# A change to a kernel

A Trainium2 kernel in raw Bass. Each change is traced through the code before it is run; then its result is given, and at the end why.

## The inputs

From the reference program:

~~~python
kernel_name = 'mk_sandwich_d1_jaxref_r4_f5bb2b'
~~~

The reference program's inputs, by name, type and shape:

~~~text
L0_attn_x: float32 [8, 512, 256]
L0_attn_Wqk_t: float32 [256, 256]
L0_attn_Wv_t: float32 [256, 256]
L0_attn_Wo_t: float32 [256, 256]
L0_attn_tau_t: float32 [16, 1, 1]
L0_attn_Wqk_c: float32 [256, 256]
L0_attn_Wv_c: float32 [256, 256]
L0_attn_Wo_c: float32 [256, 256]
L0_attn_tau_c: float32 [8, 1, 1]
L0_attn_ln1_w: float32 [256]
L0_attn_ln1_b: float32 [256]
L0_attn_ln2_w: float32 [256]
L0_attn_ln2_b: float32 [256]
L0_attn_gamma1: float32 [256]
L0_attn_gamma2: float32 [256]
L0_ffn_w_router: float32 [256, 8]
L0_ffn_w1: float32 [8, 256, 1024]
L0_ffn_b1: float32 [8, 1024]
L0_ffn_w2: float32 [8, 1024, 256]
L0_ffn_b2: float32 [8, 256]
~~~

## The kernel

This version passes the check below. Parts that the changes do not touch are left out, as marked.

~~~python
import collections
import math
import struct
from contextlib import ExitStack
import numpy as np
import concourse.bass as bass
from concourse import mybir
B, N, D = 8, 512, 256
H, DH = 16, 16
CH, CDH = 8, 32
NE, HID = 8, 1024
EPS = 1e-5
P = 128
C = N // P
KC = D // P
TOK = B * N
SUB = 256
HALVES = SUB // P
SUBTILES = (2 * TOK + NE * (SUB - 1)) // SUB
PAIRS = 2 * TOK // (2 * SUB)
SINGLES = SUBTILES - 2 * PAIRS
NUNITS = PAIRS + SINGLES
BEGUN = -(-(2 * N * (B - 2) - NE * (2 * SUB - 1)) // (2 * SUB))
LEFT_PAIRS = PAIRS - BEGUN
LEFT = SUBTILES - 2 * BEGUN
BLOCKS = HALVES * SUBTILES
STEPS_E = TOK // SUB
VE = 2 * NE
ROW = D + 4
W1ROW = (D + 1) * HID // P
W2ROW = HID * D // P + D
GROUPS = H // 4
SETS = 2 * GROUPS
UNITS = 4 * SETS
KA = 102
PRE_USES, POST_USES, LATE_USES = 7, 18, 4
# ... lines 37 to 43 stand in the diff
                      ("iota8", 4 * NE), ("region", 4 * NE), ("token", B * C), ("steps", NE * STEPS_E),
                      ("before", VE * VE), ("regions", VE), ("expert_steps", VE), ("unit", LEFT),
                      ("offset", LEFT), ("single", 3 * SINGLES), ("lane", 1), ("lanes", 2 * HALVES),
                      ("dump", BLOCKS)]:
    CONST[_name] = (_at, _width)
    _at += _width
NCONST = _at
VEC = {}
_at = 0
for _name, _width in [("gamma1", D), ("gamma2", D), ("tau_t", H), ("tau_c", 2), ("ln1_w", KC), ("ln1_b", KC),
                      ("ln2_w", KC), ("ln2_b", KC), ("router", KC * NE)]:
    VEC[_name] = (_at, _width)
# ... lines 56 to 62 stand in the diff
           11: ['top'], 13: ['prefix', 'begin']}
STEPS = [name for at in (EARLY_AT, PRE_AT, POST_AT, LATE_AT) for names in at.values() for name in names] + ['tables']
TAIL_AT = {0: [('chan', B - 2)], 2: [('chan_add', B - 2)], 4: [('chan_stats', B - 2)], 7: [('chan_norm', B - 2)],
           9: [('z3t0', B - 2), ('residual', B - 1)], 10: [('z3t1', B - 2)], 11: [('logits', B - 2)], 12: [('soft', B - 2)],
           13: [('top', B - 2)], 16: [('prefix', B - 2)],
           17: [('untok0', B - 1)], 18: [('untok1', B - 1)], 20: [('ontok', B - 1)], 22: [('proj', B - 1)], 25: [('z2', B - 1)],
           26: [('x2t', B - 1)], 28: [('qkc', B - 1)], 30: [('gram', B - 1)], 32: [('dist', B - 1)], 33: [('soft_c', B - 1)],
           36: [('mix', B - 1)], 38: [('weff', B - 1)], 40: [('chan', B - 1)], 42: [('chan_add', B - 1)], 43: [('chan_stats', B - 1)],
           45: [('chan_norm', B - 1)], 47: [('z3t0', B - 1)], 48: [('z3t1', B - 1)], 49: [('logits', B - 1)], 50: [('soft', B - 1)],
           51: [('top', B - 1)], 55: [('prefix', B - 1)], 58: [('tables', B - 1)]}
def schedule(eng, own):
    do = dict.fromkeys(STEPS + ["att", "att_end", "unit0", "drain0", "unit1", "drain1"], lambda *_: None)
    do.update(own)
    def body(b, par, att=True, early=False, pre=False, post=False, late=False, first=False):
        for pos in range(2 * SETS):
            if att:
                do["att"](b, par, pos, first)
            for flag, at, of, of_par in ((post, POST_AT, b - 1, 1 - par), (late, LATE_AT, b - 2, par), (early, EARLY_AT, b + 2, par),
                                         (pre, PRE_AT, b + 1, 1 - par)):
                for name in at.get(pos, []):
                    if flag:
                        do[name](of, of_par)
            if att:
                do["att_end"](b, par, pos, first)
    body(-2, 0, att=False, early=True)
    body(-1, 1, att=False, early=True, pre=True)
    body(0, 0, early=True, pre=True, first=True)
    body(1, 1, early=True, pre=True, post=True)
    with eng.Fori(0, B // 2 - 2) as lap:
# ... lines 92 to 98 left out
def tail(own):
    do = dict.fromkeys(STEPS, lambda *_: None)
# ... lines 101 to 105 left out
def at_least(eng, sem, value):
    if not isinstance(value, int) or value > 0:
        eng.wait_ge(sem, value)
def wait_alone(eng, sem, value, spare):
    eng.wait_ge(sem, value)
    eng.sem_inc(spare, 1)
class Chain:
    def __init__(self, eng, sem, per):
        self.eng, self.sem, self.per, self.n, self.b = eng, sem, per, 0, 0
# ... lines 115 to 120 left out
    def wait(self, spare=None):
        self.eng.wait_ge(self.sem, self.b * self.per + self.n)
        if spare is not None:
            self.eng.sem_inc(spare, 1)
def program(nc, x, weights, vecs, consts, experts1, experts2, out):
# ... lines 126 to 129 left out
    qs = nc.dram_tensor("q_parts", (KC, 3, DH, H // KC, N), bf16, kind="Internal").ap()
    ns = nc.dram_tensor("norm_parts", (3, H, N), bf16, kind="Internal").ap()
# ... lines 132 to 134 left out
    with outer:
# ... lines 136 to 139 left out
        sb, _, sem = make(outer)
        alone = sem("alone")
# ... lines 142 to 152 left out
        def stats(v, chain, src, st, mv, var, signal):
            v.sem_inc(alone, 1)
            for c in range(C):
                chain.did(v.bn_stats(st[:, c, :], src(c)))
            chain.wait(alone)
# ... lines 158 to 162 left out
        sb, pb, sem = make(outer)
# ... lines 164 to 166 left out
        OT = sb("OT", [P, GROUPS, N], f32)
# ... lines 168 to 205 left out
        sb, pb, _ = make(mix)
# ... lines 207 to 211 left out
        QP = sb("QP", [P, KC, 3, N], bf16)
        SQ = sb("SQ", [P, KC, N], f32)
        NF = sb("NF", [H, 2, N], f32)
        NP = sb("NP", [H, 3, N], bf16)
        ZERO = sb("ZERO", [P, C * ROW], f32)
        OPA = sb("OPA", [KA, 2, 8 * N], bf16)
        OPB = sb("OPB", [KA, 2, 8 * N], bf16)
        VA = sb("VA", [P, 2, C, H, 32], f32)
        E = sb("E", [P, 2, 4, 2, N], f32)
        PS = pb("PS", [P, 2, 2, N], f32)
        PO = pb("PO", [P, N], f32)
        PA = pb("PA", [P, N], f32)
        wqk, wv, wo, wqkc, wvt, woc = ([(WA, i) for i in range(2)] + [(WB, i) for i in range(4)])
        def mat(w, k, cols=slice(0, D)):
            tile, i = w
            return tile[:, i, k, cols]
        def vec(name):
            a, w = VEC[name]
            return VV[:, a:a + w]
        x_loaded, v_loaded, w_loaded, x_rest = sem("x_loaded"), sem("v_loaded"), sem("w_loaded"), sem("x_rest")
        setup_done, setup_pool, early_links = sem("setup_done"), sem("setup_pool"), sem("early_links")
        pre_links, post_links = sem("pre_links"), sem("post_links")
        z1_ready, rs_ready = sem("z1_ready"), sem("rs_ready")
        qf_ready, sq_ready, qp_ready, np_ready = sem("qf_ready"), sem("sq_ready"), sem("qp_ready"), sem("np_ready")
        pre_full, pre_free = sem("pre_full"), sem("pre_free")
        post_full = sem("post_full")
# ... lines 238 to 244 stand in the diff
        qc_ready, dg_ready, l_ready, lx_ready, at_ready = (sem("qc_ready"), sem("dg_ready"), sem("l_ready"),
                                                          sem("lx_ready"), sem("at_ready"))
        mb_ready, we_ready, z3_ready, z3t_ready = sem("mb_ready"), sem("we_ready"), sem("z3_ready"), sem("z3t_ready")
        lg_ready, pr_ready, oh_ready, slot_ready = sem("lg_ready"), sem("pr_ready"), sem("oh_ready"), sem("slot_ready")
        table_links = sem("table_links")
        rows_clear, x1_ready, x1_links = sem("rows_clear"), sem("x1_ready"), sem("x1_links")
        half_ready = sem("half_ready")
        sent, rows_free, x1_added = sem("sent"), sem("rows_free"), sem("x1_added")
        var1_ready, root1_ready = sem("var1_ready"), sem("root1_ready")
        var2_ready, root2_ready = sem("var2_ready"), sem("root2_ready")
        var3_ready, root3_ready = sem("var3_ready"), sem("root3_ready")
        begun_ready, tables_ready = sem("begun_ready"), sem("tables_ready")
        w_rest = sem("w_rest")
        post = Chain(None, post_links, STATS + C + 9)
        ends = Chain(None, end_links, 2 * STATS + C)
        late = Chain(None, late_links, 3 * C + 15)
        def emptied(eng, b, j):
            eng.wait_ge(post_free[j % 2], BANK * b + j // 2 + 2)
# ... lines 263 to 278 stand in the diff
                pe.wait_ge(pre_free, PRE_USES * B)
            else:
                pe.wait_ge(pre_free, PRE_USES * (b + BEHIND) + 5)
        def late_bank(b):
            return PB[:, 0, :] if isinstance(b, int) and b >= B - 2 else PA[:, :]
        def bank(b, j):
            if isinstance(b, int) and b == 0 and j in (1, 2):
                return PB[:, j - 1, :]
            return PA[:, :]
        def sync_program(sp):
            xv = x.rearrange("(b p c) e -> b p c e", p=P, c=C)
            sp.dma_start(X[:, 0:C, :], xv[0]).then_inc(x_loaded, 16)
            sp.dma_start(VV[:, :], vecs).then_inc(v_loaded, 16)
            sp.dma_start(KT[:, :], consts).then_inc(v_loaded, 16)
            wview = weights.rearrange("p (w k n) -> p w k n", w=6, k=KC)
            sp.dma_start(WA[:, :, :, :], wview[:, 0:2]).then_inc(w_loaded, 16)
            sp.dma_start(WB[:, :, :, :], wview[:, 2:6]).then_inc(w_rest, 16)
            for b in range(1, B):
                sp.dma_start(X[:, C * b:C * b + C, :], xv[b]).then_inc(x_rest, 16)
            sp.wait_ge(setup_pool, 6)
            def store(b, m):
                wait_alone(sp, qp_ready, KC * b + m + 1, alone)
# ... lines 301 to 317 stand in the diff
                             ZERO[:, :].unsqueeze(1).to_broadcast([P, NE, C * ROW])).then_inc(rows_clear, 16)
            def att(b, par, pos, first):
                if pos == 0:
                    load(b, 1)
                if pos == 9:
                    clear(b)
# ... lines 324 to 331 stand in the diff
        def gpsimd_program(pool):
            g = nc.gpsimd
            two_ones = struct.unpack("<f", struct.pack("<I", 0x3F803F80))[0]
            pool.sem_inc(rows_free, 1)
            g.memset(HALF[:, :, :], -0.5).then_inc(half_ready, 1)
            pool.wait_ge(half_ready, 1)
            g.memset(OPA[6 * DH:KA, :, :].bitcast(f32), two_ones).then_inc(setup_pool, 1)
            pool.wait_ge(setup_pool, 1)
            g.memset(AT[:, :, :], 0.0).then_inc(setup_pool, 1)
            g.memset(ZERO[:, :], 0.0).then_inc(setup_pool, 1)
            g.memset(COUNT[:, :, :], 0.0).then_inc(setup_pool, 1)
            def rest_of_setup():
                pool.wait_ge(z1_ready, 1)
                pool.wait_ge(setup_pool, 4)
                g.memset(OPB[6 * DH:KA, :, :].bitcast(f32), two_ones).then_inc(setup_pool, 1)
                pool.wait_ge(setup_pool, 5)
                g.memset(VA[:, :, :, :, :], 1.0).then_inc(setup_pool, 1)
            do = {}
            def qk(m):
                def step(b, par):
                    pool.wait_ge(qf_ready, KC * b + m + 1)
                    g.tensor_tensor(SQ[:, m, :], QF[:, m, :], QF[:, m, :], ALU.mult).then_inc(sq_ready, 1)
                return step
            do["qk0"], do["qk1"] = qk(0), qk(1)
            def residual(b, par):
                at_least(pool, x1_added, b)
                mus, rss = SM2[:, 4, :], SM2[:, 5, :]
# ... lines 359 to 368 left out
            def prefix(b, par):
                pool.wait_ge(rows_clear, 16 * (b + 1))
                wait_alone(pool, slot_ready, b + 1, alone)
# ... lines 372 to 378 left out
            def norm1(b, par):
                if isinstance(b, int) and b == 0:
                    pool.wait_ge(setup_pool, 4)
                pool.wait_ge(var1_ready, b + 1)
                g.tensor_tensor(SM[:, 3, :, :], SM[:, 0, :, :], HALF[:, 0:2, :], ALU.pow).then_inc(root1_ready, 1)
                if isinstance(b, int) and b == 0:
# ... lines 385 to 394 left out
                end_root(b, 0)
            do["chan"] = chan
            def chan_stats(b, par):
                end_root(b, 1)
            do["chan_stats"] = chan_stats
            return do
        def scalar_program(act):
            a = nc.scalar
            act.wait_ge(half_ready, 1)
            a.activation(WARM[:, :], HALF[:, 0, :], ACT.Exp)
            act.wait_ge(v_loaded, 32)
            do = {}
            def take(b, j):
                act.wait_ge(pre_full, PRE_USES * b + j + 1)
            def takep(b, j):
                act.wait_ge(post_full, POST_USES * b + j + 1)
                return PB[:, j % 2, :]
            def affine(dst, src, w, bias):
                return a.activation(dst, src, ACT.Identity, scale=w, bias=bias)
            def xt(k):
                def step(b, par):
                    take(b, k)
                    affine(XT[:, k, :], bank(b, k), vec("ln1_w")[:, k:k + 1], vec("ln1_b")[:, k:k + 1]).then_inc(pre_free, 1)
                return step
            do["xt0"], do["xt1"] = xt(0), xt(1)
            def qk(m):
                def step(b, par):
# ... lines 422 to 428 stand in the diff
            do["qk0"], do["qk1"] = qk(0), qk(1)
            def vv(i):
                def step(b, par):
                    take(b, 5 + i)
                    at_least(act, pv_done, SETS * (b - 1))
                    if isinstance(b, int) and b == 0:
# ... lines 435 to 448 stand in the diff
            do["ontok"] = ontok
            def x2t(b, par):
                for k in range(KC):
                    affine(X2T[:, k, :], takep(b, 8 + k), vec("ln2_w")[:, k:k + 1], vec("ln2_b")[:, k:k + 1]
                           ).then_inc(post_free[k], 1)
            do["x2t"] = x2t
            def qkc(b, par):
                for i in range(2):
                    a.copy(QC[:, 2 * i:2 * i + 2, :], takep(b, 10 + i).rearrange("p (c e) -> p c e", c=2)
                           ).then_inc(post_free[i], 1)
            do["qkc"] = qkc
            def mixc(b, par):
                a.copy(MB[:, :, :], takep(b, 14).rearrange("p (k e) -> p k e", k=2)).then_inc(post_free[0], 1)
            do["mix"] = mixc
            def weff(b, par):
                a.copy(WE[:, :, :], takep(b, 15).rearrange("p (k e) -> p k e", k=2)).then_inc(post_free[1], 1)
            do["weff"] = weff
            def z3t(k):
                def step(b, par):
                    act.wait_ge(late_full, LATE_USES * b + k + 1)
                    a.copy(Z3T[:, k, :], late_bank(b)).then_inc(late_free, 1)
                return step
            do["z3t0"], do["z3t1"] = z3t(0), z3t(1)
            def att(b, par, pos, first):
                s = pos // 2
                if first and pos == 0:
                    act.wait_ge(setup_done, 1)
                if pos % 2 == 0:
                    at_least(act, pv_done, SETS * b + s - 1)
                for i in range(2):
                    h = 2 * (pos % 2) + i
                    u = 4 * s + h
                    act.wait_ge(s_full, UNITS * b + u + 1)
# ... lines 482 to 484 left out
            def evacuate(b, g):
                act.wait_ge(pv_done, SETS * b + 2 * g + 2)
                if g == 0:
                    at_least(act, post_full, POST_USES * (b - 1) + C)
                a.copy(OT[:, g, :], PO[:, :]).then_inc(po_read, 1)
            def att_end(b, par, pos, first):
                if pos % 4 == 1:
                    if pos > 1:
                        evacuate(b, pos // 4 - 1)
                    elif not first:
                        evacuate(b - 1, GROUPS - 1)
            do["att_end"] = att_end
            do["drain1"] = lambda b, par: evacuate(b, GROUPS - 1)
# ... lines 498 to 508 left out
        def vector_program(dve):
            v = nc.vector
            post.eng = ends.eng = late.eng = dve
            for i in range(2):
                dve.sem_inc(post_free[i], 1)
            def scales():
# ... lines 515 to 523 left out
                dve.wait_ge(setup_pool, 6)
            early = Chain(dve, early_links, 2 * C + 2)
            pre = Chain(dve, pre_links, 2 * KC + 3)
            def take(b, j):
                dve.wait_ge(pre_full, PRE_USES * b + j + 1)
# ... lines 529 to 534 left out
            def norm1(b, par):
                early.at(b)
                if isinstance(b, int) and b == 0:
                    dve.wait_ge(x_loaded, 16)
                if isinstance(b, int) and b == 1:
                    dve.wait_ge(x_rest, 16 * (B - 1))
                var = SM[:, 0, :, :]
                dve.sem_inc(alone, 1)
                for c in range(C):
                    early.did(v.bn_stats(ST[:, c, :], X[:, ds(C * b + c, 1), :].rearrange("p a e -> p (a e)")))
                early.wait(alone)
# ... lines 546 to 551 left out
                early.wait()
            do["norm1"] = norm1
            def z1(b, par):
                r = SM[:, 3, :, :]
                dve.wait_ge(root1_ready, b + 1)
                at_least(dve, pre_full, PRE_USES * (b - 1) + 2)
                for c in range(C):
                    i = v.tensor_scalar(Z1[:, c:c + 1, :], xs(b, c), MV[:, c, 0:1], r[:, 1, c:c + 1],
                                        ALU.subtract, ALU.mult)
                i.then_inc(z1_ready, 1)
                v.tensor_copy(RS[:, ds(C * b, C)], r[:, 0, :]).then_inc(rs_ready, 1)
                if isinstance(b, int) and b == 0:
                    scales()
            do["z1"] = z1
            def qk(m):
                def step(b, par):
                    if m == 0:
                        pre.at(b)
                    dve.wait_ge(pre_free, PRE_USES * b + 3 + m)
                    pre.did(v.tensor_tensor(QR[:, m, :], QF[:, m, :], QP[:, m, 0, :], ALU.subtract))
                    pre.wait()
                    pre.did(v.tensor_copy(QP[:, m, 1, :], QR[:, m, :]))
                    pre.wait()
                    v.tensor_tensor(QP[:, m, 2, :], QR[:, m, :], QP[:, m, 1, :], ALU.subtract).then_inc(qp_ready, 1)
                return step
            do["split0"], do["split1"] = qk(0), qk(1)
            def sq(b, par):
# ... lines 579 to 584 stand in the diff
                pre.wait()
                pre.did(v.tensor_copy(NP[:, 1, :], NF[:, 1, :]))
                pre.wait()
                v.tensor_tensor(NP[:, 2, :], NF[:, 1, :], NP[:, 1, :], ALU.subtract).then_inc(np_ready, 1)
            do["sq"] = sq
            def untok(half):
                def step(b, par):
                    if half == 0:
                        post.at(b)
                    for c in (2 * half, 2 * half + 1):
                        ps = takep(b, c).rearrange("p (h e) -> p h e", e=32)
                        post.did(v.reciprocal(REC[:, c, :], ps[:, :, DH]))
                        post.wait()
                        v.tensor_tensor(ON[:, c, :].rearrange("p (h e) -> p h e", e=DH), ps[:, :, 0:DH],
                                        REC[:, c, :].unsqueeze(2).to_broadcast([P, H, DH]), ALU.mult).then_inc(post_free[c % 2], 1)
                return step
            do["untok0"], do["untok1"] = untok(0), untok(1)
            def post_stats(src):
                stats(v, post, src, ST2, MV2[:, 0, :, :], SM2[:, 0, :], var2_ready)
            def end_stats(src):
                stats(v, ends, src, ST2, MV2[:, 1, :, :], SM2[:, 1, :], var3_ready)
            def post_root(b):
                dve.wait_ge(root2_ready, b + 1)
                return MV2[:, 0, :, :], SM2[:, 3, :]
            def end_root(b, n):
                dve.wait_ge(root3_ready, 2 * b + n + 1)
                return MV2[:, 1, :, :], SM2[:, 2, :]
            def proj(b, par):
                dve.wait_ge(x1_ready, 2 * (b + 1))
                dve.sem_inc(alone, 1)
# ... lines 615 to 627 left out
            def gram(b, par):
                v.tensor_copy(GS[:, :, :], takep(b, 12)[:, 0:2 * P].rearrange("p (k e) -> p k e", k=2)).then_inc(post_free[0], 1)
                emptied(dve, b, 12)
                v.tensor_tensor(DG[:, :, :], GS[:, :, :], const("ident").unsqueeze(1).to_broadcast([P, 2, P]),
# ... lines 632 to 702 left out
            def top(b, par):
# ... lines 704 to 709 left out
                late.wait(alone)
                for c in range(C):
                    late.did(v.max(TOP[:, c, :], PR[:, c, :]))
                late.wait(alone)
# ... lines 714 to 731 left out
                for c in range(C):
                    late.did(v.tensor_tensor(COUNT[:, c + 1, :], COUNT[:, c, :], PX[:, 1, c, :], ALU.add))
                    late.wait()
                late.did(v.tensor_tensor(RK[:, 0, :, :], COUNT[:, 0:C, :], PX[:, 0, :, :], ALU.add))
                late.wait()
                late.did(v.tensor_copy(COUNT[:, 0, :], COUNT[:, C, :]))
                late.did(v.tensor_tensor(RK[:, 0, :, :], RK[:, 0, :, :],
                                         const("region").rearrange("p (c e) -> p c e", e=NE), ALU.add))
                late.wait()
                for k in range(2):
                    late.did(v.tensor_tensor(RK[:, 1 + k, :, :], RK[:, 0, :, :], OH[:, k, :, :], ALU.mult))
                late.wait()
                late.did(v.reduce_sum(SF[:, :, :], RK[:, 1:3, :, :], AX.X))
                late.wait()
                v.tensor_copy(SLOT[:, :, :], SF[:, :, :]).then_inc(slot_ready, 1)
            do["prefix"] = prefix
            def begin(b, par):
                if isinstance(b, int) and b == B - 3:
                    fill_begun(nc, dve, table_links, begun_ready, COUNT, const, QR[:, :, :].rearrange("p k n -> p (k n)"), TAKEN, tables)
            do["begin"] = begin
            def rest(b, par):
                fill_tables(nc, dve, table_links, tables_ready, COUNT, TAKEN, const,
                            OT[:, :, :].rearrange("p g n -> p (g n)"), tables)
            do["tables"] = rest
            return do
        def tensor_program(pe):
# ... lines 758 to 763 stand in the diff
                else:
                    at_least(pe, pre_free, PRE_USES * b + j)
                if j == 5:
                    at_least(pe, late_free, LATE_USES * (b - BEHIND) + 4)
                return bank(b, j)
            def give_late(b, j):
                if j == 0:
                    others_emptied(pe, b)
                at_least(pe, late_free, LATE_USES * b + j)
                return late_bank(b)
            def givep(b, j):
                pe.wait_ge(post_free[j % 2], BANK * b + j // 2 + 1)
                return PB[:, j % 2, :]
            do = {}
            def pv(b, par, s, jc):
                g, jp = s // 2, s % 2
                if jc == 0:
                    pe.wait_ge(e_ready, UNITS * b + 4 * s + 4)
                    if s == 0:
                        pe.wait_ge(pre_free, PRE_USES * (b + 1))
                    if jp == 0:
                        at_least(pe, po_read, GROUPS * b + g)
                for h in range(4):
                    i = t.matmul(PO[32 * h:32 * h + 32, :], VA[:, par, 2 * jp + jc, 4 * g + h, :],
                                 E[:, s % 2, h, jc, :], start=(jp == 0 and jc == 0), stop=(jp == 1 and jc == 1))
                if jc == 1:
                    i.then_inc(pv_done, 1)
            def att(b, par, pos, first):
                s = pos // 2
                m = s // (SETS // 2)
                if pos % GROUPS == 0:
                    pe.wait_ge(op_loaded[pos // GROUPS], LOADS * (b + 1))
                for i in range(2):
                    h = 2 * (pos % 2) + i
                    u = 4 * s + h
                    at_least(pe, e_ready, UNITS * b + u - 1)
# ... lines 800 to 804 left out
                    ins.then_inc(s_full, 1)
# ... lines 806 to 814 left out
            def xt(k):
                def step(b, par):
                    pe.wait_ge(z1_ready, b + 1)
                    ps = give(b, k)
                    for c in range(C):
                        i = t.transpose(ps[:, c * P:c * P + P], Z1[:, c, k * P:k * P + P], ident)
                    i.then_inc(pre_full, 1)
                return step
            do["xt0"], do["xt1"] = xt(0), xt(1)
            def qk(m):
                def step(b, par):
                    ps = give(b, 2 + m)
                    if isinstance(b, int) and b == 0:
# ... lines 828 to 830 left out
                    i.then_inc(pre_full, 1)
                return step
            do["qk0"], do["qk1"] = qk(0), qk(1)
            def sq(b, par):
                ps = give(b, 4)
                for m in range(KC):
                    pe.wait_ge(sq_ready, KC * b + m + 1)
                    i = t.matmul(ps[0:H, :], const("indicator")[:, H * m:H * m + H], SQ[:, m, :], start=(m == 0), stop=(m == KC - 1))
                i.then_inc(pre_full, 1)
            do["sq"] = sq
            def vv(i):
                def step(b, par):
# ... lines 843 to 848 left out
                    ins.then_inc(pre_full, 1)
                return step
            do["v0"], do["v1"] = vv(0), vv(1)
            def untok(half):
                def step(b, par):
                    pe.wait_ge(po_read, GROUPS * (b + 1))
                    if isinstance(b, int) and b == B - 1:
                        pe.wait_ge(late_free, LATE_USES * b)
                    for c in (2 * half, 2 * half + 1):
                        ps = givep(b, c)
                        for g in range(GROUPS):
                            i = t.transpose(ps[:, g * P:g * P + P], OT[:, g, c * P:c * P + P], ident)
# ... lines 861 to 863 left out
            def ontok(b, par):
                emptied(pe, b, 2)
                emptied(pe, b, 3)
                for m in range(KC):
                    ps = givep(b, 4 + m)
                    for c in range(C):
                        i = t.transpose(ps[:, c * P:c * P + P], ON[:, c, m * P:m * P + P], ident)
# ... lines 871 to 881 left out
            def proj(b, par):
                if isinstance(b, int) and b == 0:
# ... lines 884 to 888 left out
            def x2t(b, par):
                pe.wait_ge(z2_ready, b + 1)
                for k in range(KC):
                    ps = givep(b, 8 + k)
                    for c in range(C):
                        i = t.transpose(ps[:, c * P:c * P + P], Z2[:, c, k * P:k * P + P], ident)
# ... lines 895 to 938 left out
            do["chan"] = chan
            def z3t(k):
                def step(b, par):
                    pe.wait_ge(z3_ready, b + 1)
                    ps = give_late(b, k)
                    for c in range(C):
                        i = t.transpose(ps[:, c * P:c * P + P], PAY[:, c, k * P:k * P + P], ident)
                    i.then_inc(late_full, 1)
                return step
            do["z3t0"], do["z3t1"] = z3t(0), z3t(1)
            def logits(b, par):
                pe.wait_ge(late_free, LATE_USES * b + KC)
                ps = give_late(b, 2)
                for c in range(C):
                    for k in range(KC):
                        i = t.matmul(ps[:, c * NE:c * NE + NE], Z3T[:, k, c * P:c * P + P], vec("router")[:, k * NE:k * NE + NE],
                                     start=(k == 0), stop=(k == KC - 1))
                i.then_inc(late_full, 1)
            do["logits"] = logits
            def prefix(b, par):
                pe.wait_ge(oh_ready, b + 1)
                ps = give_late(b, 3)
                sel = OH[:, 2, :, :].rearrange("p c e -> p (c e)")
                t.matmul(ps[:, 0:C * NE], const("lower"), sel, start=True, stop=True)
                t.matmul(ps[:, C * NE:2 * C * NE], const("ones"), sel, start=True, stop=True).then_inc(late_full, 1)
            do["prefix"] = prefix
# ... lines 965 to 971 stand in the diff
            experts = stage2(nc, make(apart), tables, tables_ready, const, rows, ys, experts1, experts2, begun)
            block = apart.enter_context(nc.Block())
            @block.sync
            def _(sp):
                schedule(sp, sync_program(sp))
                experts.sync(sp)
            @block.gpsimd
            def _(pool):
                do = gpsimd_program(pool)
                units = experts.gpsimd(pool, do)
                schedule(pool, do)
                units()
            @block.scalar
            def _(act):
                do = scalar_program(act)
                units = experts.scalar(act, do)
                schedule(act, do)
                units()
            @block.vector
            def _(dve):
                do = vector_program(dve)
                units = experts.vector(dve, do)
                schedule(dve, do)
                units()
            @block.tensor
            def _(pe):
# ... lines 998 to 1013 left out
def fill_begun(nc, dve, table_links, begun_ready, COUNT, const, free, TAKEN, tables):
# ... lines 1015 to 1028 left out
    over, full, start, ends = take(NE, most), take(NE), take(NE), take(NE)
# ... lines 1030 to 1057 left out
    dve.sem_inc(begun_ready, 1)
# ... lines 1059 to 1061 left out
    S, at = LEFT, [0]
# ... lines 1063 to 1080 left out
    over, count, kinds = take(NE, STEPS_E), take(NE), take(VE)
# ... lines 1082 to 1091 left out
    used, whole, from_pair = take(1), start[:, NE:NE + 1], take(1)
# ... lines 1093 to 1139 left out
def stage2(nc, made, tables, tables_ready, const, rows, ys, experts1, experts2, begun):
# ... lines 1141 to 1144 left out
    sb, pb, sem = made
# ... lines 1146 to 1166 left out
    Y = sb("Y", [P, 2, TB, D], f32)
    PH = pb("PH", [P, BANKS, WIDE], f32)
    PY = pb("PY", [P, TB, D], f32)
    PT = pb("PT", [P, WIDE], f32)
    x_gathered = [sem("x_gathered0"), sem("x_gathered1")]
    w1_loaded, w2_loaded = sem("w1_loaded"), sem("w2_loaded")
    y_sent = [sem("y_sent0"), sem("y_sent1")]
    w1_hi, w1_lo, w2_hi, w2_lo = sem("w1_hi"), sem("w1_lo"), sem("w2_hi"), sem("w2_lo")
    b1_ready, g_ready, b2_ready = sem("b1_ready"), sem("g_ready"), sem("b2_ready")
    xt_full, x_hi, x_lo, note_links = sem("xt_full"), sem("x_hi"), sem("x_lo"), sem("note_links")
    h_full, h_raw, h_hi, h_lo = sem("h_full"), sem("h_raw"), sem("h_hi"), sem("h_lo")
    y_region, y_ready = sem("y_region"), sem("y_ready")
    NOTES = 6
    def turn_blocks(t):
        return sum(blocks_of(u) for u in range(t % 2, t + 1, 2))
    def piece(tile, q):
        return tile[:, q * PIECE:(q + 1) * PIECE]
    def region(part, j):
        return HP[:, part, j * WIDE:(j + 1) * WIDE]
    def chunks_per_group(t):
        return HC // groups_of(t)
    def width(t):
        return blocks_of(t) * P
    def chunk_free(t, c):
        return first_group(t) + c // chunks_per_group(t) + 1
    def first_slot(t):
        return sum(groups_of(u) + HC for u in range(t))
# ... lines 1194 to 1200 stand in the diff
            row = nc.sync.value_load(WI[0:1, t:t + 1], min_val=0, max_val=(NE - 1) * P)
            if t >= 1:
                sp.wait_ge(b1_ready, t)
                sp.wait_ge(w1_lo, PIECES * t)
            sp.dma_start(WG1[:, :], experts1[bass.ds(row, P), :]).then_inc(w1_loaded, 16)
            if t == 0:
                sp.wait_ge(begun["s_full"], UNITS * B)
                sp.wait_ge(begun["rows_clear"], 16 * B)
            if t >= 1:
                sp.wait_ge(b2_ready, t)
                sp.wait_ge(w2_lo, PIECES * t)
            sp.dma_start(WG2[:, :], experts2[bass.ds(row, P), :]).then_inc(w2_loaded, 16)
    def gpsimd(pool, do):
        g = nc.gpsimd
        at_slot = tail(do)
        def gather_rows(t):
# ... lines 1217 to 1223 stand in the diff
                pool.wait_ge(tables_ready, 1)
            if t >= 2:
                pool.wait_ge(xt_full, KC * (t - 1))
                pool.wait_ge(g_ready, t - 1)
            for i in range(blocks_of(t)):
                b = first_block(t) + i
                g.indirect_dma_start(out=XG[:, t % 2, i, :], out_offset=None, in_=rows,
                                     in_offset=IND(ap=RI[:, b // HALVES, b % HALVES:b % HALVES + 1], axis=0)
                                     ).then_inc(x_gathered[t % 2], 16)
        def send(t):
            pool.wait_ge(y_ready, first_block(t + 1))
            for i in range(blocks_of(t)):
                g.indirect_dma_start(out=ys, out_offset=IND(ap=DI[:, t % 2, i:i + 1], axis=0),
                                     in_=Y[:, t % 2, i, :], in_offset=None).then_inc(y_sent[t % 2], 16)
        def weigh_bias(t):
            n = blocks_of(t)
            pool.wait_ge(g_ready, t + 1)
            pool.wait_ge(w2_loaded, 16 * (t + 1))
            if t == 0:
                pool.wait_ge(begun["pv_done"], SETS * B)
            if t >= 2:
                pool.wait_ge(y_ready, first_block(t - 1))
            g.tensor_tensor(BW[:, t % 2, 0:n, :], WG2[:, HC * D:].unsqueeze(1).to_broadcast([P, n, D]),
                            G[:, t % 2, 0:n].unsqueeze(2).to_broadcast([P, n, D]), ALU.mult).then_inc(b2_ready, 1)
        def begin(b, par):
            if isinstance(b, int) and b == B - 3:
# ... lines 1250 to 1276 left out
    def scalar(act, do):
# ... lines 1278 to 1280 left out
            act.wait_ge(xt_full, KC * t + k + 1)
            if t >= 1 and k == 0:
                act.wait_ge(h_full, first_group(t))
            a.copy(XP[:, 0, k, 0:width(t)], PT[:, 0:width(t)]).then_inc(x_hi, 1)
        def bias(t):
            act.wait_ge(w1_loaded, 16 * (t + 1))
            a.copy(B1[:, :], WG1[:, KC * HID:]).then_inc(b1_ready, 1)
        def first_hi(t, n):
            q = PIECE_ORDER[n]
            a.copy(piece(W1P[:, 0, :], q), piece(WG1, q)).then_inc(w1_hi, 1)
        def second_hi(t, q):
            if q == 0:
                act.wait_ge(w2_loaded, 16 * (t + 1))
            if t >= 1:
                act.wait_ge(y_region, chunk_free(t - 1, 2 * q + 1))
            a.copy(piece(W2P[:, 0, :], q), piece(WG2, q)).then_inc(w2_hi, 1)
        def hidden(t, j):
            n, u = chunks_per_group(t), first_group(t) + j
            if j == 0:
                act.wait_ge(b1_ready, t + 1)
            act.wait_ge(h_full, u + 1)
            for k in range(n):
                r = PH[:, u % BANKS, k * width(t):(k + 1) * width(t)]
                last = a.activation(r, r, ACT.Gelu_apprx_tanh, bias=B1[:, n * j + k:n * j + k + 1])
            last.then_inc(h_raw, 1)
            act.wait_ge(h_raw, u + 1)
            if t >= 1:
# ... lines 1308 to 1314 stand in the diff
            turned(0, 0)
        do["unit0"] = unit0
        do["unit1"] = lambda *_: turned(0, 1)
        def units():
            for q in range(PIECES):
                second_hi(0, q)
            for t in range(NUNITS):
                for j in range(groups_of(t)):
                    hidden(t, j)
                    at_slot(first_slot(t) + j)
                for c in range(HC):
                    if t + 1 < NUNITS:
                        if c == 0:
                            turned(t + 1, 0)
                            bias(t + 1)
                        if c < PIECES:
                            first_hi(t + 1, c)
                        if c == PIECES:
                            turned(t + 1, 1)
                        if c % 2 == 1:
                            second_hi(t + 1, c // 2)
                    at_slot(first_slot(t) + groups_of(t) + c)
        return units
    def vector(dve, do):
        v = nc.vector
        at_slot = tail(do)
        notes = Chain(dve, note_links, NOTES)
# ... lines 1342 to 1388 left out
        def unit0(*_):
# ... lines 1390 to 1393 left out
        def unit1(*_):
# ... lines 1395 to 1420 left out
    def tensor(pe, do):
# ... lines 1422 to 1441 left out
        def turn(t, k):
            if k == 0:
                pe.wait_ge(x_gathered[t % 2], 16 * turn_blocks(t))
            at_least(pe, x_lo, KC * t + k)
            for i in range(blocks_of(t)):
                last = m.transpose(PT[:, i * P:i * P + P], XG[:, t % 2, i, k * P:k * P + P], const("ident"))
            last.then_inc(xt_full, 1)
        def second(t, c):
# ... lines 1450 to 1453 left out
            if c == 0 and t == 0:
                pe.wait_ge(begun["po_read"], GROUPS * B)
# ... lines 1456 to 1467 left out
        def unit0(*_):
            pe.wait_ge(begun["pre_free"], PRE_USES * B)
            pe.wait_ge(begun["late_free"], LATE_USES * (B - 2))
            turn(0, 0)
        do["unit0"] = unit0
        do["unit1"] = lambda *_: turn(0, 1)
# ... lines 1474 to 1487 left out
def stage3(nc, make, X, const, ys, out):
# ... lines 1489 to 1495 left out
    with ctx:
        sb, pb, sem = make(ctx)
# ... lines 1498 to 1503 left out
        S = pb("S", [P, SLOTS, C, D], f32)
# ... lines 1505 to 1511 left out
        def done(i):
            return sum(n for _, _, n in CHUNKS[:i])
        @block.sync
        def _(sp):
            for b in range(B):
                sp.dma_start(YC[:, b, :, :, :].rearrange("p k c e -> p k (c e)"), yv[b]).then_inc(loaded[b], 16)
            for i, (b, c, n) in enumerate(CHUNKS):
                sp.wait_ge(added, i + 1)
                sp.dma_start(ov[b][:, c:c + n, :], T[:, b, c:c + n, :]).then_inc(stored, 16)
            sp.wait_ge(stored, 16 * len(CHUNKS))
        @block.tensor
        def _(pe):
            m = nc.tensor
            for _ in range(WARM_UPS):
                m.matmul(S[:, SLOTS - 1, C - 1, 0:P], const("ident"), const("ident"), start=True, stop=True)
            for i, (b, c, n) in enumerate(CHUNKS):
# ... lines 1528 to 1530 left out
                for a in range(c, c + n, 2):
                    for k in range(2):
                        last = m.matmul(S[:, b % SLOTS, a:a + 2, :].rearrange("p c e -> p (c e)"), const("ident"),
# ... lines 1534 to 1536 left out
        def _(pool):
# ... lines 1538 to 1547 left out
        def _(dve):
# ... lines 1549 to 1573 left out
        def _(act):
# ... lines 1575 to 1579 left out
def constants():
# ... lines 1581 to 1585 left out
    put("ident", p == q)
# ... lines 1587 to 1605 left out
def kernel(**inputs):
    import concourse.bacc as bacc
    from concourse.bass_utils import run_bass_kernel_spmd
    g = {k.split("_", 2)[2]: np.asarray(v) for k, v in inputs.items()}
# ... lines 1610 to 1639 left out
~~~

## The check

Each version is built for the chip and then run in the instruction-level simulator with its race detector on. The run must end, and the outputs must be finite and agree with the reference within bounds. A version can fail by a data race, a semaphore race, a deadlock, NaN or inf, wrong values, a read of memory that it has not written, or a refusal by the build. The simulator fills memory that was never written with NaN and refuses most reads of bytes that still belong to an earlier tile. The race detector takes semaphore waits and drains, with what follows from them, as order. Queue order serves between TensorE's matmuls and transposes, except in the row-tile case below; on another engine it does not order a compute instruction's write after an earlier compute instruction's read, whatever the distance. It also counts as data races, when nothing orders them, two engines on one PSUM bank and 32-partition quadrant, reads included; two matmuls from different row tiles of one tiling mode into one bank and quadrant; and two Pool instructions in which different Q7 cores both read or both write the same 16 partitions, the cores being counted from each operand's start partition. A wait on an engine's compute instruction covers its earlier compute instructions. Most reads of SBUF or PSUM bytes last written under another tensor's name are refused, padding included.

## Change 1, to the kernel above

~~~diff
--- before.py
+++ after.py
@@ -37,7 +37,8 @@
 BEHIND = 3
 BANK = POST_USES // 2
 LOADS = 16 * 11
-STORES = 16 * (3 * KC + 1)
+PARTS = 16 * 3
+SPARE = 8
 CONST = {}
 _at = 0
 for _name, _width in [("ident", P), ("lower", P), ("ones", P), ("neg_half", P), ("indicator", 2 * H),
@@ -56,7 +57,7 @@
     _at += _width
 NVEC = _at
 EARLY_AT = {8: ['norm1'], 9: ['z1']}
-PRE_AT = {0: ['xt0'], 1: ['xt1'], 2: ['qk0'], 3: ['qk1'], 4: ['split0'], 6: ['split1', 'sq'], 14: ['v0'], 15: ['v1']}
+PRE_AT = {0: ['xt0'], 1: ['xt1'], 2: ['qk0'], 3: ['qk1'], 4: ['split0'], 6: ['sq', 'split1'], 14: ['v0'], 15: ['v1']}
 POST_AT = {2: ['residual', 'untok0'], 3: ['untok1'], 4: ['ontok'], 5: ['proj'], 6: ['z2'], 8: ['x2t'], 9: ['qkc'], 10: ['gram'],
            11: ['dist'], 12: ['soft_c'], 14: ['mix'], 15: ['weff']}
 LATE_AT = {0: ['chan'], 1: ['chan_add'], 4: ['chan_stats'], 5: ['chan_norm'], 7: ['z3t0'], 8: ['z3t1'], 9: ['logits'], 10: ['soft'],
@@ -238,7 +239,7 @@
         late_full, late_free, late_links = sem("late_full"), sem("late_free"), sem("late_links")
         end_links = sem("end_links")
         post_free = [sem("post_free0"), sem("post_free1")]
-        q_written = sem("q_written")
+        q_stored, n_stored = [sem("q_stored0"), sem("q_stored1")], sem("n_stored")
         op_loaded = [sem(f"op_loaded{g}") for g in range(GROUPS)]
         s_full, e_ready, pv_done, po_read = sem("s_full"), sem("e_ready"), sem("pv_done"), sem("po_read")
         on_ready, otn_ready, z2_ready, x2t_ready = sem("on_ready"), sem("otn_ready"), sem("z2_ready"), sem("x2t_ready")
@@ -263,16 +264,18 @@
         def operand(tile, g):
             first = g % 2 * 4
             return tile[:, g // 2, :].rearrange("p (h n) -> p h n", h=H // KC)[:, first:first + 4]
-        def load_keys(eng, g):
+        def load_keys(eng, b, g):
             a, first = operand(OPA, g), g % 2 * 4
             v = qs[g // 2].rearrange("k d h n -> (k d) h n")[:, first:first + 4]
             for at, parts in ((0, 3), (3, 2), (5, 1)):
                 eng.dma_start(a[DH * at:DH * (at + parts)], v[0:DH * parts]).then_inc(op_loaded[g], 16)
+            eng.wait_ge(n_stored, 16 * (b + 1))
             eng.dma_start(a[6 * DH:6 * DH + 3], ns[:, 4 * g:4 * g + 4, :]).then_inc(op_loaded[g], 16)
-        def load_queries(eng, g):
+        def load_queries(eng, b, g):
             o, first = operand(OPB, g), g % 2 * 4
             for at, part in ((5, 2), (4, 1), (3, 1), (2, 0), (1, 0), (0, 0)):
                 eng.dma_start(o[DH * at:DH * at + DH], qs[g // 2][part][:, first:first + 4]).then_inc(op_loaded[g], 16)
+            eng.wait_ge(n_stored, 16 * (b + 1))
             eng.dma_start(o[6 * DH + 3:6 * DH + 6], ns[:, 4 * g:4 * g + 4, :]).then_inc(op_loaded[g], 16)
         def others_emptied(pe, b):
             if isinstance(b, int) and b + BEHIND >= B:
@@ -301,17 +304,19 @@
                 for g in (2 * m, 2 * m + 1):
                     at_least(sp, op_loaded[g], LOADS * b)
                 for k in range(3):
-                    sp.dma_start(qs[m][k].rearrange("d h n -> h d n"), QP[:, m, k, :]).then_inc(q_written, 16)
+                    sp.dma_start(qs[m][k].rearrange("d h n -> h d n"), QP[:, m, k, :]).then_inc(q_stored[m], 16)
             def store_norms(b):
-                at_least(sp, np_ready, b + 1)
-                sp.dma_start(ns.rearrange("x h n -> h x n"), NP[:, :, :]).then_inc(q_written, 16)
+                wait_alone(sp, np_ready, b + 1, alone)
+                for g in range(GROUPS):
+                    at_least(sp, op_loaded[g], LOADS * b)
+                sp.dma_start(ns.rearrange("x h n -> h x n"), NP[:, :, :]).then_inc(n_stored, 16)
             def load(b, m):
-                wait_alone(sp, q_written, STORES * (b + 1), alone)
+                wait_alone(sp, q_stored[m], PARTS * (b + 1), alone)
                 at_least(sp, s_full, UNITS * b - UNITS // 2 * (1 - m))
                 for g in (2 * m, 2 * m + 1):
-                    load_keys(sp, g)
                     if not (isinstance(b, int) and b == 0 and g == 0):
-                        load_queries(sp, g)
+                        load_keys(sp, b, g)
+                        load_queries(sp, b, g)
             def clear(b):
                 sp.dma_start(rows.rearrange("(e b p r) f -> b p e (r f)", e=NE, b=B, p=P)[ds(b, 1)]
                              .rearrange("a p e f -> (a p) e f"),
@@ -324,8 +329,11 @@
             do = {"att": att}
             def sq(b, par):
                 store(b, 0)
+                store_norms(b)
+                if isinstance(b, int) and b == 0:
+                    sp.wait_ge(q_stored[0], PARTS)
+                    load_queries(sp, b, 0)
                 store(b, 1)
-                store_norms(b)
                 load(b, 0)
             do["sq"] = sq
             return do
@@ -422,7 +430,7 @@
                     take(b, 2 + m)
                     at_least(act, sq_ready, KC * b)
                     at_least(act, qp_ready, KC * b)
-                    at_least(act, q_written, STORES * b)
+                    at_least(act, q_stored[m], PARTS * b)
                     a.copy(QF[:, m, :], bank(b, 2 + m)).then_inc(qf_ready, 1)
                     a.copy(QP[:, m, 0, :], bank(b, 2 + m)).then_inc(pre_free, 1)
                 return step
@@ -435,14 +443,11 @@
                         act.wait_ge(setup_pool, 6)
                     a.copy(VA[:, par, 2 * i:2 * i + 2, :, 0:DH],
                            PA[:, :].rearrange("p (c h d) -> p c h d", c=2, h=H)).then_inc(pre_free, 1)
+                    if isinstance(b, int) and b == 0 and i == 1:
+                        act.wait_ge(q_stored[0], PARTS)
+                        load_keys(act, b, 0)
                 return step
             do["v0"], do["v1"] = vv(0), vv(1)
-            def sq(b, par):
-                if isinstance(b, int) and b == 0:
-                    act.wait_ge(q_written, STORES)
-                    act.wait_ge(setup_pool, 6)
-                    load_queries(act, 0)
-            do["sq"] = sq
             def ontok(b, par):
                 for m in range(KC):
                     a.copy(OTN[:, m, :], takep(b, 4 + m)).then_inc(post_free[m], 1)
@@ -579,6 +584,7 @@
                 take(b, 4)
                 v.tensor_copy(NF[:, 0, :], PA[0:H, :]).then_inc(pre_free, 1)
                 dve.wait_ge(pre_free, PRE_USES * b + 5)
+                at_least(dve, n_stored, 16 * b)
                 pre.did(v.tensor_copy(NP[:, 0, :], NF[:, 0, :]))
                 pre.wait()
                 pre.did(v.tensor_tensor(NF[:, 1, :], NF[:, 0, :], NP[:, 0, :], ALU.subtract))
@@ -758,6 +764,8 @@
             t = nc.tensor
             ident = const("ident")
             pe.wait_ge(v_loaded, 32)
+            for _ in range(SPARE):
+                t.matmul(PO[:, 0:P], ident, ident, start=True, stop=True)
             def give(b, j):
                 if isinstance(b, int) and b == 0 and j < 4:
                     at_least(pe, pre_free, KC if j >= KC else 0)
@@ -965,7 +973,7 @@
             return do
         tables = (RI, WI, OK, DUMP, FE)
         mix.close()
-        begun = dict(begun_ready=begun_ready, pre_full=pre_full, pre_free=pre_free, q_written=q_written, s_full=s_full,
+        begun = dict(begun_ready=begun_ready, pre_full=pre_full, pre_free=pre_free, q_stored=q_stored, n_stored=n_stored, s_full=s_full,
                      rows_clear=rows_clear, pv_done=pv_done, po_read=po_read, late_free=late_free)
         apart = ExitStack()
         with apart:
@@ -1194,7 +1202,9 @@
     def sync(sp):
         sp.wait_ge(begun["begun_ready"], 1)
         sp.wait_ge(begun["pre_full"], PRE_USES * B)
-        sp.wait_ge(begun["q_written"], STORES * B)
+        for m in range(KC):
+            sp.wait_ge(begun["q_stored"][m], PARTS * B)
+        sp.wait_ge(begun["n_stored"], 16 * B)
         for t in range(NUNITS):
             if t == BEGUN:
                 sp.wait_ge(tables_ready, 1)
@@ -1217,7 +1227,9 @@
             if t == 0:
                 pool.wait_ge(begun["begun_ready"], 1)
                 pool.wait_ge(begun["pre_full"], PRE_USES * B)
-                pool.wait_ge(begun["q_written"], STORES * B)
+                for m in range(KC):
+                    pool.wait_ge(begun["q_stored"][m], PARTS * B)
+                pool.wait_ge(begun["n_stored"], 16 * B)
             if t == 1:
                 pool.wait_ge(begun["rows_clear"], 16 * B)
             if t == BEGUN:
@@ -1308,7 +1320,9 @@
                 act.wait_ge(y_region, first_group(t - 1) + j + 1)
             a.copy(region(0, j), PH[:, u % BANKS, :]).then_inc(h_hi, 1)
         def unit0(*_):
-            act.wait_ge(begun["q_written"], STORES * B)
+            for m in range(KC):
+                act.wait_ge(begun["q_stored"][m], PARTS * B)
+            act.wait_ge(begun["n_stored"], 16 * B)
             bias(0)
             for n in range(PIECES):
                 first_hi(0, n)
~~~

### Trace

**Step 1. The hunks, in order.**
- Constants: `STORES` goes; `PARTS = 48` and `SPARE = 8` arrive.
- `PRE_AT[6]` becomes `['sq', 'split1']` on every engine.
- `q_written` splits into `q_stored[0]`, `q_stored[1]` and `n_stored`.
- `load_keys` and `load_queries` take `b` and wait on `n_stored` before the norm rows of OPA or OPB.
- SP `store`, `store_norms` and `load` use the new semaphores; b = 0, g = 0 leaves `load` entirely.
- SP `sq`: norms stored before half 1; queries of group 0 loaded early for b = 0.
- ACT `qk` waits `q_stored[m]`; ACT `v1` loads keys of group 0 for b = 0; ACT `sq` is removed.
- DVE `sq` gains a wait on `n_stored` before writing NP.
- PE issues eight matmuls into PO at the start.
- Stage 2 (dict, SP, Pool, ACT) waits on all three new semaphores.

**Step 2. Do the load counts still reach `LOADS = 176`?** Keys are 3 + 1 DMAs, queries 6 + 1, so 11 × 16 = 176 per group. For b = 0, g = 0, SP issues 7 (112) and ACT issues 4 (64), and `load(0, 0)` skips that group. `step` reaches ACT with b = 0 once for i = 1, in `body(-1, …, pre=True)`. PE's wait for 176 at position 0 therefore needs both shares. No `op_loaded[0]` increment beyond 176 can come early: `load(1, 0)` waits `s_full` ≥ 32 − 16 = 16, and those units follow PE's wait.

**Step 3. DVE order and chain counts.** `Chain(dve, pre_links, 2 * KC + 3)` allows 7 links per batch. The new order gives n = 2 after `split0`, 5 after `sq`, 7 after `split1`. Each `did` is followed by a wait, so the next batch starts at 7(b + 1). `pre.at(b)` stays in `split0`, which still runs first.

**Step 4. Can `sq` before `split1` block?** DVE `sq` needs `pre_full` 7b + 5. PE `sq` needs `pre_free` 7b + 4 (ACT `qk1`) and `sq_ready` 2b + 2 (Pool). Pool needs `qf_ready`, from ACT. Besides `pre_full` 7b + 3 + m from PE's `qk`, ACT `qk` at b waits on `sq_ready` 2b, `qp_ready` 2b and `q_stored[m]` 48b, which belong to batch b − 1. Nothing here needs `split1` of b. `split1` then waits for 7b + 4, which is already met. The fifth `pre_free` increment cannot come before the fourth, because PE waits for the fourth.

**Step 5. SP and ACT for b = 0.** SP waits `qp_ready` 1, stores three parts, waits `np_ready` 1, stores norms, waits `q_stored[0]` 48, issues six query loads, waits `n_stored` 16, issues the seventh, then waits `qp_ready` 2. DVE supplies these in that order. ACT at position 15 waits `q_stored[0]` 48 and `n_stored` 16; SP posts both without needing ACT past `qk1`. No cycle.

**Step 6. Middle trip, b = 3.** `store_norms(3)` waits for 528 on all four groups, so the batch 2 reads of `ns` have landed. Were groups 2 and 3 of batch 2 already issued? `load(2, 1)` is at position 0 of body 2, and SP's `sq` for b = 3 at position 6 of the same body. They were, so no deadlock. `store(3, m)` keeps its waits on the readers of `qs[m]`. Loads read only `qs[m]`, behind `q_stored[m]` 48·4 = 192, and `ns`, behind `n_stored` 64.

**Step 7. Did the narrower ACT wait uncover a buffer?**
- QP[:, m]: its only DMA reader is `store(b−1, m)`, counted by `q_stored[m]`. DVE's parts 1 and 2 follow through `pre_free` 7b + 3 + m.
- QF and QR: `qp_ready` 2b covers the last `split1`, `sq_ready` 2b the Pool reads.
- SQ: Pool writes again after `qf_ready`; ACT first took `pre_full` 7b + 3, a PE instruction later than `sq(b−1)`, so PE's reads are done.
- NP: the new `at_least(dve, n_stored, 16 * b)` stands before its first write.
- NF[:, 1] and the final NP op of b − 1: `n_stored` 16b follows SP's `np_ready` b, which that op raises.
- NF[:, 0] is written before the `n_stored` wait. Its two earlier readers, the copy to NP 0 and the subtraction, were both covered by `pre.wait()` in b − 1.

**Step 8. OPA memset against ACT's key DMAs.** Pool writes ones to rows 96–101; keys overwrite 96–98. The removed ACT `sq` held `act.wait_ge(setup_pool, 6)`. Is that wait lost? `vv` still has `act.wait_ge(setup_pool, 6)` for b = 0 ahead of the copies, so it precedes `load_keys(act, b, 0)`. For OPB, SP waits `setup_pool` 6 before anything is stored.

**Step 9. Could new waits be met by mixed increments?** Each q threshold is a full set of three DMAs, n a single one. The next set for m cannot begin before ACT's next `qk` feeds `qp_ready`, and ACT's waits precede that. The next norm store needs `np_ready`, after DVE's own wait. The thresholds stay full multiples of 16, as the Trainium skill's DMA page demands.

**Step 10. Spare matmuls.** `t.matmul(PO[:, 0:P], ident, ident, …)` follows `v_loaded` 32, both DMAs on that semaphore, so KT has landed. Output is 128 fp32 columns in PO's one bank. `pv` later writes PO with K = 128, the same row tile, in TensorE order, and starts each 32-row quadrant with `start=True`; the PSUM page of the Trainium skill says this clears that quadrant's bits over the bank. ACT reads PO only after `pv_done`. The PSUM tiles shown do not put another engine in PO then.

**Step 11. Reuse of freed space.** Stage 2's SP, Pool and ACT wait 384 on each q semaphore and 128 on `n_stored`, together all earlier stores to `qs` and `ns`. `fill_begun` reuses QR in body 7; `split1(7)`, the last reader, ran in body 6. DVE's later chain waits cover it. Lines such as 1342–1393 are left out; nothing printed still names `q_written` or `STORES`.

**Step 12. Weighing.** No fault was found. The riskiest new access is ACT's load of group 0 keys into OPA and from `ns`; it is closed by `setup_pool` 6 in `vv`, `q_stored[0]` 48 and the `n_stored` wait inside `load_keys`. The next riskiest is NP's rewriting, closed by DVE's `n_stored` wait. The forecast is a pass, with remaining doubt in the omitted lines.

Verdict before the run: it passes the check (chance of passing: 87 in 100).

### Result

The version passed the check. It also gave the right result on a Trainium2 chip.

## Why change 1 passed

A near version failed with a data race:

~~~text
RaceCondition: Single-core race (core 0)
WRITE(norm_parts) without proper synchronization with prior op READ(norm_parts) that updates op_loaded2 to 176, but this WRITE only waited on op_loaded2 >= 0. Both are SDMA packets (numbered per (queue, engine) ring, over the whole run, in the order their producers registered them): prior is packets on HWDGE queue of SP (qSPDynamicHW) engines 0,1,2 (#47 on engine 0); current is packets on HWDGE queue of SP (qSPDynamicHW) engines 0,1,2,3,4,5,6,7,8,9,10,11,12,13,14,15 (#62 on engine 0): the two DMAs spray these bytes over their engines differently (or the simulator does not know which engine mov [cut]
[cut]
~~~

From that version to this one:

~~~diff
--- before.py
+++ after.py
@@ -307,5 +307,7 @@
                     sp.dma_start(qs[m][k].rearrange("d h n -> h d n"), QP[:, m, k, :]).then_inc(q_stored[m], 16)
             def store_norms(b):
-                at_least(sp, np_ready, b + 1)
+                wait_alone(sp, np_ready, b + 1, alone)
+                for g in range(GROUPS):
+                    at_least(sp, op_loaded[g], LOADS * b)
                 sp.dma_start(ns.rearrange("x h n -> h x n"), NP[:, :, :]).then_inc(n_stored, 16)
             def load(b, m):
~~~

The weak place is `store_norms(b)`, which the change moves ahead of `store(b, 1)`. Before the move, both `store` calls came first, and their loops over `(2 * m, 2 * m + 1)` waited on `op_loaded` of all four groups. After the move only groups 0 and 1 are waited for, while `load_keys` and `load_queries` of groups 2 and 3 also read `ns`.

The loop `for g in range(GROUPS): at_least(sp, op_loaded[g], LOADS * b)` in `store_norms` restores the wait.

The near version lacks that loop. Its message names a WRITE(norm_parts) that waited on `op_loaded2 >= 0`, against a READ that brings it to 176. 176 is `LOADS * 1`, so the pair is likely `store_norms(1)` against the batch 0 norm load of group 2. `load(0, 1)` is issued at position 0 of body 0 and `store_norms(1)` at position 6. PE waits for `op_loaded[2]` only at position 8, so no TensorE wait helps.

Both DMAs are on SP. The rule comes from the message and from the Trainium skill's DMA page: one queue does not order two DMAs that spray the same bytes over their engines differently; the completion semaphore does.

The added `wait_alone` on `np_ready` concerns another semaphore and does not order this pair.

The trace in hindsight. Step 6 decided it: it asks whether the batch 2 reads of `ns` have landed, finds the wait for 528 (176 × 3) on all four groups, and checks that `load(2, 1)` was issued earlier, at position 0 against 6. That is the pair the near version raced on, two batches earlier. Step 12 ranked ACT's key load and the rewriting of NP above it; the near run shows the `ns` store was a place that really broke.

Recounted and right: 11 DMAs per group, 7 chain links, 48 × 8 = 384, 16 × 8 = 128. Step 11 leaned on left-out lines; the pass settles its doubt about stale names, and the chip run agrees with the result.

To carry over. When a DMA store is moved ahead of another store on the same queue, list the semaphore waits that the other one gave it and check that every reader of the moved store's DRAM buffer is still waited for, since queue order does not order two DMAs that spray the same bytes over their engines differently.
